# A change to a kernel

A Trainium2 kernel in raw Bass. Each change is traced through the code before it is run; then its result is given, and at the end why.

## The inputs

From the reference program:

~~~python
kernel_name = 'mk_conv_attn_hybrid_d4_conv_nchw512_r4_86b449'
~~~

The reference program's inputs, by name, type and shape:

~~~text
x: float32 [16, 128, 32, 32]
L0_conv_conv_w: float32 [128, 8, 3, 3]
L0_conv_bn1_gamma: float32 [128]
L0_conv_bn1_beta: float32 [128]
L0_conv_bn2_gamma: float32 [128]
L0_conv_bn2_beta: float32 [128]
L0_conv_prelu_a: float32 [128]
L1_conv_w_qkv: float32 [384, 128]
L1_conv_w_dw: float32 [384, 1, 5, 5]
L1_conv_w_pw: float32 [48, 8, 8]
L1_conv_w_proj: float32 [128, 256]
L1_conv_bn_gamma: float32 [128]
L1_conv_bn_beta: float32 [128]
L2_attn_wq_s: float32 [128, 128]
L2_attn_wk_s: float32 [128, 128]
L2_attn_wv_r: float32 [128, 32]
L2_attn_wq_r: float32 [128, 128]
L2_attn_wk_ret: float32 [16, 16]
L2_attn_w_out: float32 [128, 128]
L2_ffn_router_w: float32 [11, 128]
L2_ffn_W1: float32 [6, 128, 341]
L2_ffn_b1: float32 [6, 341]
L2_ffn_W2: float32 [6, 341, 128]
L2_ffn_b2: float32 [6, 128]
L3_attn_Wq: float32 [128, 4096]
L3_attn_bq: float32 [4096]
L3_attn_Wk: float32 [128, 1024]
L3_attn_bk: float32 [1024]
L3_attn_Wv: float32 [128, 1024]
L3_attn_bv: float32 [1024]
L3_attn_Wo: float32 [1024, 128]
L3_attn_bo: float32 [128]
L3_ffn_gate_w: float32 [1, 128, 8]
L3_ffn_experts: float32 [8, 128, 128]
~~~

## The kernel

This version passes the check below. Parts that the changes do not touch are left out, as marked.

~~~python
from contextlib import ExitStack
import concourse.bass as bass
from concourse import mybir
F32 = mybir.dt.float32
BF16 = mybir.dt.bfloat16
ALU = mybir.AluOpType
ACT = mybir.ActivationFunctionType
AX = mybir.AxisListType
C = 128
B = 16
HW = 32
N = HW * HW
T = B * N
CH = 512
NCH = T // CH
EPS = 1e-5
class Chain:
    def __init__(self, eng, sem, base=0):
        self.eng, self.sem, self.base, self.n = eng, sem, base, 0
# ... lines 20 to 33 left out
    def sb(self, name, shape, dt=F32):
        return self.ctx.enter_context(self.nc.sbuf_tensor(f"{self.tag}_{name}", shape, dt))
    def ps(self, name, shape, dt=F32):
        return self.ctx.enter_context(self.nc.psum_tensor(f"{self.tag}_{name}", shape, dt))
    def sem(self, name):
        self.sems.append(self.nc.alloc_semaphore(f"{self.tag}_{name}"))
        return self.sems[-1]
# ... lines 41 to 54 left out
        s = m.sem("step")
# ... lines 56 to 69 left out
def rsqrt_eps(g, step, K, out, var, eps):
    n = out.shape[-1]
    step(g.tensor_scalar(out, var, float(eps), None, ALU.add))
    step(g.tensor_tensor(out, out, K["neghalf"][:, 0:n], ALU.pow))
def phase_conv(nc, K, D, X):
# ... lines 75 to 78 left out
    with Mem(nc, "conv") as m:
        Y = m.sb("Y", [C, T])
        stats = K["stats"]
        mv = m.sb("mv", [C, B, 2])
        gmask = m.sb("gmask", [C, C])
        sm = m.sb("small", [C, 20, B])
# ... lines 85 to 103 left out
        mask_ready = m.sem("mask_ready")
        img_ready = m.sem("img_ready")
# ... lines 106 to 126 stand in the diff
                    g.dma_start(par[:, i:i + 1], col(D["L0_conv_" + name])).then_inc(par_in, 16)
                g.dma_start(wrow[:, :], D["conv_w"]).then_inc(par_in, 16)
# ... lines 129 to 138 left out
                rsqrt_eps(g, step, K, RG, VG, EPS)
# ... lines 140 to 147 left out
                rsqrt_eps(g, step, K, S2, V2, EPS)
                g.sem_inc(s2_ready, 1)
            @block.tensor
            def _(pe):
# ... lines 152 to 157 left out
                with pe.Fori(0, B // 2) as i:
                    for u in range(2):
                        pe.wait_ge(img_ready, 2 * i + u + 1)
                        for h in range(2):
                            pe.wait_ge(acc_saved, 4 * i + 2 * u + h - 1 + 2)
# ... lines 163 to 169 left out
            def _(v):
# ... lines 171 to 193 left out
                step(v.tensor_scalar(C0, C0, -1.0, None, ALU.mult))
# ... lines 195 to 198 left out
                step(v.tensor_mul(RV, RG, RG))
# ... lines 200 to 206 left out
                step(v.tensor_scalar(A1, RG, S1, None, ALU.mult))
                step(v.tensor_scalar(BB1, C0, M1, S1, ALU.subtract, ALU.mult))
                step(v.tensor_scalar(BB1, BB1, B1v, None, ALU.add))
# ... lines 210 to 224 left out
                step(v.tensor_reduce(SW, wrow[:, :], AX.X, ALU.add, apply_absolute_value=True))
# ... lines 226 to 228 left out
                with v.Fori(0, NCH // 2) as i:
                    for h in range(2):
                        v.wait_ge(acc_saved, 2 * i + h + 1 + 2)
                        v.bn_stats(stats[:, bass.ds(2 * i + h, 1), :],
                                   Y[:, bass.ds((2 * i + h) * CH, CH)]).then_inc(stat_done, 1)
                v.wait_ge(stat_done, NCH)
                step(v.bn_aggr(csum[:, :], stats[:, :, :]))
# ... lines 236 to 238 left out
                v.wait_ge(s2_ready, 1)
                step(v.tensor_mul(S2, S2, SW))
# ... lines 241 to 262 stand in the diff
                a.activation(wtap[:, :, :], wtap[:, :, :], ACT.Sign).then_inc(act, 1)
                a.wait_ge(coef1_ready, 1)
                a.wait_ge(border_ready, 2)
                a.sem_inc(acc_saved, 2)
                def signs(b, u):
                    a.activation(img[u][:, 1:HW + 1, 1:HW + 1],
                                 X[:, bass.ds(b * N, N)].rearrange("c (y x) -> c y x", x=HW), ACT.Sign,
                                 bias=sm[:, 9, bass.ds(b, 1)], scale=sm[:, 8, bass.ds(b, 1)]).then_inc(img_ready, 1)
                def save(b, h):
                    a.wait_ge(acc_ready, 2 * b + h + 1)
                    a.copy(Y[:, bass.ds(b * N + h * CH, CH)], acc[h][:, :]).then_inc(acc_saved, 1)
                signs(0, 0)
                signs(1, 1)
                with a.Fori(0, B // 2 - 1) as i:
                    for u in range(2):
                        save(2 * i + u, 0)
                        save(2 * i + u, 1)
                        signs(2 * i + u + 2, u)
# ... lines 281 to 307 stand in the diff
PATTERN = ((0, 0), (0, 1), (0, 2), (0, 3))
# ... lines 309 to 319 left out
def tap_weights(w_dw):
# ... lines 321 to 325 left out
    for g, (gy, gx) in enumerate(PLACES):
        for t, (py, px) in enumerate(PATTERN):
            y, x = gy + py, gx + px
            if 0 <= y < 5 and 0 <= x < 5 and (y, x) not in seen:
                seen.add((y, x))
                out[t, :, :, :, g] = w[:, :, :, y, x].transpose(2, 0, 1)
    for s, (y, x) in enumerate(SINGLES):
        seen.add((y, x))
# ... lines 334 to 336 left out
def wait_if(eng, sem, value):
    if not isinstance(value, int) or value > 0:
        eng.wait_ge(sem, value)
def over_batches(eng, batch):
    batch(0, 0, 0)
    batch(1, 1, 0)
    with eng.Fori(1, B // 2 - 1) as i:
        for u in range(2):
            batch(2 * i + u, u, 0)
    batch(B - 2, 0, 0)
    batch(B - 1, 1, 1)
# ... lines 348 to 350 left out
        23: [("vk", "base")]}
# ... lines 352 to 358 stand in the diff
    for g in range(TAP_SLOTS):
        yield g, [s for s in SLOT.get(g, ()) if not (last if "base" in s else first)]
def phase_linatt(nc, K, D, X):
    with Mem(nc, "la") as m:
# ... lines 363 to 368 left out
        dwq = m.sb("dwq", [C, N])
# ... lines 370 to 376 left out
        agg = m.sb("agg", [C, 2, N])
        q_base = [m.sb(f"qb{u}", [C, N]) for u in range(2)]
        q_agg = m.sb("qa", [C, N])
# ... lines 380 to 384 left out
        rec = m.sb("rec", [C, CH])
# ... lines 386 to 391 stand in the diff
        tp = [bank[:, :].rearrange("p (r c) -> p r c", c=C) for bank in rb]
        nb = [m.ps(f"nb{u}", [C, CH]) for u in range(2)]
# ... lines 394 to 399 stand in the diff
        rep_in = {p: m.sem(f"rep_in{p}") for p in (1, 2)}
# ... lines 401 to 407 left out
        y_out = [m.sem("y_out0"), m.sem("y_out1")]
# ... lines 409 to 416 left out
        def acc_project(b):
            return 12 * b - 6 if not isinstance(b, int) or b else 0
        def acc_aggregate(b, last):
            return 12 * b + (6 if last else 12)
        def tp_base(b):
            return 10 * b - 4 if not isinstance(b, int) or b else 0
        def tp_aggregate(b, last):
            return 10 * b + (6 if last else 12)
        def vk_base(b):
# ... lines 426 to 434 stand in the diff
                sp.dma_start(dwt[:, :, :, :], D["w_taps"]).then_inc(w_in, 16)
                sp.dma_start(taps[:, :], D["w_qtaps"]).then_inc(w_in, 16)
                def replicate(b, u):
                    for p in (1, 2):
                        sp.wait_ge(acc_saved, 12 * b + 2 * p if not isinstance(b, int) or b else 2 * p + 2)
                        for j in range(4):
# ... lines 441 to 447 stand in the diff
                g.memset(pad[0][:, :, :], 0.0).then_inc(pad_zero, 1)
# ... lines 449 to 461 left out
                g.sem_inc(const_ready, 1)
                with g.Fori(0, B) as b:
                    for h in range(2):
                        g.wait_ge(y_saved, 2 * b + h + 1)
                        g.dma_start(D["proj"][:, bass.ds(b * N + h * CH, CH)], y[h][:, :]).then_inc(y_out[h], 16)
                g.wait_ge(y_out[0], 16 * B)
                g.wait_ge(y_out[1], 16 * B)
# ... lines 469 to 478 stand in the diff
                        if c == 3 and isinstance(b, int) and b == 1:
                            pe.wait_ge(vk_saved, 1)
                        pe.matmul(acc[(c + 2) % 4][:, :], wqkv[:, p, :], X[:, bass.ds(b * N + h * CH, CH)],
# ... lines 482 to 485 left out
                def four_taps(b, n, c, g, last):
                    p, h = c // 2 + 1, c % 2
                    if g == 0 and c < 2:
                        if h == 0:
                            pe.wait_ge(rep_in[1], 256 * b + 256)
                        wait_if(pe, acc_saved, n if last else n + c - 3)
                    if g == NF - 1 and c == 1:
                        pe.wait_ge(rep_in[2], 256 * b + 256)
                        wait_if(pe, acc_saved, n)
                        if not isinstance(b, int) or b:
# ... lines 496 to 521 left out
                def queries(b, n, last):
                    pe.wait_ge(tap_done, TAPS * b + TAPS)
                    wait_if(pe, y_saved, 2 * b)
                    for h in range(2):
                        pe.wait_ge(acc_saved, n + 1 + h)
# ... lines 527 to 530 left out
                def work(step, b, u, last, n_acc):
                    kind = step[0]
                    base = "base" in step
                    if kind == "tp":
# ... lines 535 to 537 left out
                        if c == 0:
                            pe.wait_ge(acc_saved, (acc_project(b) if base else acc_aggregate(b, last)) + 6)
# ... lines 540 to 548 left out
                    elif kind == "vk":
                        tiles = 9 if base else 8
                        n = tp_base(b) if base else tp_aggregate(b, last)
                        pe.wait_ge(acc_saved, n_acc + 2 if base else n_acc)
# ... lines 553 to 557 left out
                    elif kind == "den":
                        pe.wait_ge(vk_saved, vk_aggregate(b, last) + 1)
                        pe.wait_ge(acc_saved, n_acc)
# ... lines 561 to 566 left out
                    elif kind == "nr":
                        h = step[1]
                        pe.wait_ge(rec_ready, b + 1)
                        if h == 0:
                            pe.wait_ge(tp_saved, tp_aggregate(b, True) + 4 if last or isinstance(b, int) and b == B - 2
# ... lines 572 to 585 left out
                    else:
                        h = step[1]
                        pe.wait_ge(o_ready, 4 * b + 2 * h + 2)
                        pe.wait_ge(acc_saved, n_acc + 1)
                        if h == 1:
                            pe.wait_ge(y_saved, 2 * b + 1)
                        pe.matmul(yp[:, :], wproj[:, 0, :], o[0][:, :], start=True, stop=False)
                        pe.matmul(yp[:, :], wproj[:, 1, :], o[1][:, :], start=False, stop=True).then_inc(y_mm, 1)
# ... lines 594 to 599 stand in the diff
                    n = acc_aggregate(b, last)
                    for i, steps in slot_work(isinstance(b, int) and b == 0, last):
                        taps_at(b, n, i, last)
                        for step in steps:
                            work(step, b + 1 if "base" in step else b - 1, 1 - u, False, n)
                    queries(b, n, last)
                over_batches(pe, batch)
                for step in OUTPUTS:
                    work(step, B - 1, 1, True, acc_aggregate(B - 1, True) + 4)
# ... lines 609 to 614 stand in the diff
                step(v.tensor_tensor(pwt[:, :, :, :].rearrange("p a j c -> p (a j) c"),
                                     pwt[:, :, :, :].rearrange("p a j c -> p (a j) c"),
# ... lines 617 to 622 left out
                v.sem_inc(wagg_ready, 1)
                step(v.memset(densel[:, :, :], 0.0))
# ... lines 625 to 630 stand in the diff
                    if kind == "vk":
                        w, s = (u, 0) if base else (2, 1)
# ... lines 633 to 639 left out
                    elif kind == "den":
                        v.wait_ge(den_ready, b + 1)
                        v.tensor_scalar(rec[:, :], dp[:, :], EPS_ATT, None, ALU.add).then_inc(den_read, 1)
# ... lines 643 to 651 left out
                def tap(b, u, t):
# ... lines 653 to 657 left out
                    else:
                        v.wait_ge(tap_done, TAPS * b + t)
                        v.scalar_tensor_tensor(out, image, taps[:, t:t + 1], out, ALU.mult, ALU.add).then_inc(tap_done, 1)
                def statistics(b):
                    for h in range(2):
                        v.wait_ge(y_saved, 2 * b + h + 1)
                        v.bn_stats(stats[:, bass.ds(2 * b + h, 1), :], y[h][:, :]).then_inc(y_stat, 1)
                for step in BASE_STEPS:
                    work(step, 0, 0, False)
                def batch(b, u, last):
                    first = isinstance(b, int) and b == 0
                    t = 0
                    for i, steps in slot_work(first, last):
                        for t in range(t, t + TAPS_AT.get(i, 0)):
                            tap(b, u, t)
# ... lines 673 to 678 stand in the diff
                for step in OUTPUTS:
                    work(step, B - 1, 1, True)
# ... lines 681 to 686 stand in the diff
                    for c in range(6):
                        p, h = divmod(c, 2)
                        if h == 0 and (not isinstance(b, int) or b >= 2):
# ... lines 690 to 695 left out
                        a.copy(interior(u, p, 16 * h, 16), acc[(c + 2) % 4][:, :].rearrange("c (y x) -> c y x", x=HW)).then_inc(acc_saved, 1)
                def chunk(b, c, last):
# ... lines 698 to 700 left out
                    if part == 2:
                        a.activation(q_agg[:, cols], acc[h][:, :], ACT.Relu).then_inc(acc_saved, 1)
                    else:
                        if h == 0:
                            wait_if(a, tp_ready, tp_aggregate(b - 1, False) + 2 * part + 2 if not isinstance(b, int) or b else 0)
                        a.copy(agg[:, part, cols], acc[c][:, :]).then_inc(acc_saved, 1)
                def work(step, b, last):
                    if step[0] == "tp":
# ... lines 709 to 714 left out
                        if p == 1:
                            a.activation(kT[:, lo:hi, :], tp[c % 2][:, 0:hi - lo, :], ACT.Relu).then_inc(tp_saved, 1)
# ... lines 717 to 724 left out
                    elif step[0] == "y":
# ... lines 726 to 728 left out
                        wait_if(a, y_out[h], 16 * b)
# ... lines 730 to 733 left out
                def batch(b, u, last):
                    if not last:
                        project(b + 1, 1 - u)
                    for i, steps in slot_work(isinstance(b, int) and b == 0, last):
                        for c in DRAIN_AT.get(i, ()):
# ... lines 739 to 744 stand in the diff
                for step in OUTPUTS:
                    work(step, B - 1, True)
def phase_linatt_norm(nc, K, D, X):
    with Mem(nc, "lan") as m:
        y = [m.sb(f"y{u}", [C, 2 * N]) for u in range(2)]
# ... lines 750 to 755 left out
        lin_ready, sum_ready = m.sem("lin_ready"), m.sem("sum_ready")
        pool, vec = m.sem("pool"), m.sem("vec")
        W = 2 * N
        NT = T // W
        with nc.Block() as block:
            @block.sync
            def _(sp):
                def load(k, u):
                    sp.dma_start(y[u][:, :], D["proj"][:, bass.ds(k * W, W)]).then_inc(y_in[u], 16)
                load(0, 0)
                load(1, 1)
                with sp.Fori(1, NT // 2) as i:
                    for u in range(2):
                        sp.wait_ge(sum_ready, 2 * i + u - 1)
# ... lines 770 to 779 left out
            def _(v):
                step = Chain(v, vec)
                step(v.bn_aggr(mv[:, :], K["stats"][:, :, :]))
# ... lines 783 to 789 left out
                with v.Fori(0, NT // 2) as i:
                    for u in range(2):
                        v.wait_ge(lin_ready, 2 * i + u + 1)
                        xb = X[:, bass.ds((2 * i + u) * W, W)]
                        v.tensor_add(xb, xb, y[u][:, :]).then_inc(sum_ready, 1)
            @block.scalar
            def _(a):
                a.wait_ge(coef_ready, 1)
                with a.Fori(0, NT // 2) as i:
                    for u in range(2):
                        a.wait_ge(y_in[u], 16 * i + 16)
                        a.activation(y[u][:, :], y[u][:, :], ACT.Identity, bias=T0, scale=S).then_inc(lin_ready, 1)
def over(eng, total, step, r=2, peel=1):
# ... lines 803 to 811 left out
class LayerNorm:
    def __init__(self, m, K, X, r=2):
        self.K, self.X, self.r = K, X, r
# ... lines 815 to 824 left out
    def sync(self, sp, n, u):
        wait_if(sp, self.front_ready, n - self.r + 1)
        sp.dma_start(self.xs[u][:, :], self.X[:, bass.ds(n * CH, CH)]).then_inc(self.staged[u], 16)
# ... lines 828 to 850 left out
    def gpsimd(self, g, n, u):
        g.wait_ge(self.mv_ready, n + 1)
        wait_if(g, self.xt_ready, n - self.r + 1)
        rstd, shift = self.ab[u][:, 0, :], self.ab[u][:, 1, :]
        g.tensor_tensor(rstd, self.mv[u][:, :, 1], self.K["eps"][:, :], ALU.add).then_inc(self.gp, 1)
# ... lines 856 to 858 left out
        g.tensor_tensor(shift, self.mv[u][:, :, 0], rstd, ALU.mult).then_inc(self.gp, 1)
        g.wait_ge(self.gp, 3 * n + 3)
        g.tensor_tensor(shift, shift, self.K["negone"][:, :], ALU.mult).then_inc(self.ab_ready, 1)
    def scalar(self, a, n, u, used=None):
# ... lines 863 to 866 left out
        for r in range(4):
            last = a.activation(self.xt[u][:, r, :], self.front[u][:, r, :], ACT.Identity,
                                bias=self.ab[u][:, 1, r:r + 1], scale=self.ab[u][:, 0, r:r + 1])
# ... lines 870 to 882 left out
def phase_attn_prep(nc, K, D, X):
    R = 4
    with Mem(nc, "ap") as m:
# ... lines 886 to 903 left out
        with nc.Block() as block:
            @block.sync
            def _(sp):
# ... lines 907 to 909 left out
                def store(k, w, last):
# ... lines 911 to 914 left out
                    sp.dma_start(D["u"][:, bass.ds(4 * k, 4), :], us[w][:, :, :]).then_inc(u_out[w], 16)
                over(sp, NCH, store, R)
                for w in range(R):
                    sp.wait_ge(z_out[w], 16 * NCH // R)
                    sp.wait_ge(u_out[w], 16 * NCH // R)
# ... lines 920 to 930 left out
                def step(n, w, last):
                    ln.gpsimd(g, n, w % 2)
                    if not isinstance(n, int) or n > 1:
                        lows(n - 2, (w - 2) % R)
# ... lines 935 to 943 left out
                def step(n, u, last):
                    ln.tensor_back(pe, n, u)
                    if ahead(n):
                        ln.tensor_front(pe, n + 2, u)
                    pe.wait_ge(ln.saved, n + 1)
                    for z, w in enumerate((wq, wk)):
                        wait_if(pe, left1, 2 * n - 1 + z)
                        pe.matmul(pz[z][:, :], w[:, :], xc[u][:, :], start=True, stop=True).then_inc(z_ready, 1)
                    for h in range(2):
                        wait_if(pe, uv_saved, 2 * n - 1 + h)
                        for r in range(2):
                            k = 2 * h + r
                            done = pe.matmul(puv[h][:, r, :], xc[u][:, k * C:(k + 1) * C], wuv[:, :], start=True, stop=True)
                        done.then_inc(uv_ready, 1)
# ... lines 958 to 969 left out
                def step(n, w, last):
                    u = w % 2
                    wait_if(v, uv_ready, 2 * n - 2)
                    ln.vector_save(v, n, xc[u][:, :])
                    if not isinstance(n, int) or n > 0:
                        results(n - 1, (w - 1) % R)
                    if ahead(n):
                        ln.vector_stats(v, n + 2, u)
# ... lines 978 to 992 left out
            def _(a):
                def step(n, w, last):
                    if not isinstance(n, int) or n > 0:
                        mids(n - 1, (w - 1) % R)
                    if not last:
                        ln.scalar(a, n + 1, (w + 1) % 2)
                    if ahead(n, 3):
                        ln.sync(a, n + 3, (w + 1) % 2)
                    for z in range(2):
                        a.wait_ge(z_ready, 2 * n + z + 1)
                        wait_if(a, z_out[w], 16 // R * (n - w))
                        a.activation(part[w][:, z, 0, :], pz[z][:, :], ACT.Copy, scale=SCALE if z == 0 else 1.0).then_inc(high, 1)
# ... lines 1005 to 1025 left out
SUM_AT = (30, 14)
# ... lines 1027 to 1050 left out
def phase_attn(nc, K, D, X):
# ... lines 1052 to 1056 left out
    with Mem(nc, "at") as m:
# ... lines 1058 to 1061 left out
        sums = m.sb("sums", [C, 4, CH])
# ... lines 1063 to 1078 left out
        w_in, const_ready = m.sem("w_in"), m.sem("const_ready")
# ... lines 1080 to 1097 left out
        def side_at(b, what, last=False):
# ... lines 1099 to 1121 left out
        with nc.Block() as block:
            @block.sync
            def _(sp):
# ... lines 1125 to 1136 left out
                def values_of(b, u):
                    sp.dma_start(rvt[u][:, :, :], D["u"][:, bass.ds(8 * b, 8), C:C + RVW]).then_inc(rv_in[u], 16)
                def search_of(b, h):
                    sp.dma_start(ub[h][:, :, :], D["u"][:, bass.ds(8 * b + 4 * h, 4), 0:C]).then_inc(u_in[h], 16)
# ... lines 1141 to 1170 left out
            def _(g):
                for u in range(2):
                    g.memset(ko[u][KQ:KM, :, :], 1.0).then_inc(const_ready, 1)
                def pair(b, i):
# ... lines 1175 to 1177 left out
                    g.tensor_tensor(pairs[i % 2][:, :, :], P[a][:, :, :], P[a + 1][:, :, :], ALU.add).then_inc(pair_done, 1)
                def retrieve(b, h, part, tokens):
# ... lines 1180 to 1199 left out
                    elif part == 3:
                        g.wait_ge(e_ready, 2 * b + h + 1)
                        g.tensor_tensor(sm1[:, :], sim[:, :, 0], sim[:, :, 1], ALU.add).then_inc(esum_ready, 1)
# ... lines 1203 to 1230 left out
            def _(pe):
                pe.wait_ge(w_in, 16)
                pe.wait_ge(const_ready, 2)
                def fill(w, b, u, free, bank):
                    wait_if(pe, side_saved, free)
                    kind = w[0]
                    if kind == "max":
                        s, rest = divmod(w[1], 16)
# ... lines 1239 to 1260 left out
                def score(b, u, k, i):
                    g, j = divmod(k, 8)
                    half, quad = divmod(g, 2)
# ... lines 1264 to 1319 left out
            def _(v):
                def drain(w, b, u, at, bank):
# ... lines 1322 to 1356 left out
                    else:
                        xb = X[:, bass.ds((b - 1) * N + w[1] * CH, CH)]
# ... lines 1359 to 1383 left out
            def _(a):
# ... lines 1385 to 1393 left out
                def save(b, g, what):
                    half, quad = divmod(g, 2)
# ... lines 1396 to 1429 left out
def phase_norm(nc, K, X, Y, tag, tokens=None):
# ... lines 1431 to 1443 left out
                def step(n, u, last):
                    if tokens is None:
                        ln.scalar(a, n, u)
                        return
                    wait_if(a, tok_out[u], 16 // R * (n - u))
                    ln.scalar(a, n, u)
                    a.wait_ge(ln.xt_ready, n + 1)
                    a.dma_start(tokens[bass.ds(n * CH, CH), :].rearrange("(r p) c -> p r c", p=C), ln.xt[u][:, :, :])\
                     .then_inc(tok_out[u], 16)
# ... lines 1453 to 1458 left out
                def step(n, u, last):
                    ln.tensor_back(pe, n, u)
                    if ahead(n, R):
                        ln.tensor_front(pe, n + R, u)
# ... lines 1463 to 1467 left out
                def step(n, u, last):
                    ln.vector_save(v, n, Y[:, bass.ds(n * CH, CH)])
                    if ahead(n, R):
                        ln.vector_stats(v, n + R, u)
# ... lines 1472 to 1477 left out
FT = 16
# ... lines 1479 to 1575 left out
def phase_ffn(nc, K, D, X, Y, wcol, b2w):
    R = 4
    LEAD = 2
    with Mem(nc, "ff") as m:
# ... lines 1580 to 1589 left out
        with nc.Block() as block:
# ... lines 1591 to 1596 left out
            def _(pe):
                pe.wait_ge(w_in, 48)
                def up(b, j):
                    wait_if(pe, h_ready, ITEMS * b + j - R + 1)
                    half, f = divmod(j, FT)
                    pe.matmul(ph[j % R][:, :], w1[:, f, :], Y[:, bass.ds(b * N + half * CH, CH)],
                              start=True, stop=True).then_inc(h_mm, 1)
                def batch(b, u, last):
                    pe.wait_ge(w2_ready, b + 1)
                    for j in range(ITEMS):
                        half, f = divmod(j, FT)
                        if j + LEAD < ITEMS:
                            up(b, j + LEAD)
                        elif not last:
                            up(b + 1, j + LEAD - ITEMS)
                        if f == 0:
                            wait_if(pe, x_ready, 2 * b + half - 1)
                        pe.wait_ge(h_ready, ITEMS * b + j + 1)
                        done = pe.matmul(po[half][:, :], w2s[u][:, f, :], hs[j % R][:, :],
                                         start=(f == 0), stop=(f == FT - 1)).then_inc(h_used, 1)
# ... lines 1617 to 1620 left out
            def _(a):
                a.wait_ge(w_in, 48)
                def batch(b, u, last):
                    for j in range(ITEMS):
                        a.wait_ge(h_mm, ITEMS * b + j + 1)
                        wait_if(a, h_used, ITEMS * b + j - R + 1)
                        a.activation(hs[j % R][:, :], ph[j % R][:, :], ACT.Gelu,
                                     bias=b1[:, j % FT:j % FT + 1]).then_inc(h_ready, 1)
                over_batches(a, batch)
            @block.vector
            def _(v):
                v.wait_ge(w_in, 48)
                def scale(b, u):
# ... lines 1634 to 1636 left out
                def batch(b, u, last):
                    for half in range(2):
                        v.wait_ge(h_used, ITEMS * b + FT * (half + 1))
                        xb = X[:, bass.ds(b * N + half * CH, CH)]
                        v.scalar_tensor_tensor(xb, po[half][:, :], b2w[:, bass.ds(b, 1)], xb, ALU.add, ALU.add)\
                         .then_inc(x_ready, 1)
                        if half == 0 and not last:
                            scale(b + 1, 1 - u)
# ... lines 1645 to 1648 left out
def phase_gqa(nc, K, D, X, Y):
    GH = G8 * H4
    TL = N // C
    with Mem(nc, "gq") as m:
# ... lines 1653 to 1670 left out
        bias = [m.sb(f"bias{u}", [C, 1]) for u in range(2)]
# ... lines 1672 to 1685 left out
        with nc.Block() as block:
            @block.sync
            def _(sp):
# ... lines 1689 to 1692 left out
                def step(b, u, last):
                    wait_if(sp, s_mm, b - 1)
                    sp.dma_start(ys[u][:, :], Y[:, bass.ds(b * N, N)]).then_inc(y_in[u], 16)
                over(sp, B, step)
            @block.tensor
            def _(pe):
# ... lines 1699 to 1723 left out
                def sums(b):
                    pe.wait_ge(w_ready, b + 1)
                    pe.matmul(pws[:, :, :], K["ones"][:, :], sc[:, :, :], start=True, stop=True).then_inc(ws_mm, 1)
# ... lines 1727 to 1729 left out
                def step(b, u, last):
                    if not isinstance(b, int) or b + 2 < B:
                        scores(b + 2, u)
                    pe.wait_ge(a_ready, b + 1)
                    for h in range(2):
                        wait_if(pe, x_ready, 2 * b - 1 + h)
                        pe.matmul(po[h][:, :], A[u][:, :], Y[:, bass.ds(b * N + h * CH, CH)], start=True, stop=True).then_inc(o_mm, 1)
                    if not last:
                        sums(b + 1)
                over(pe, B, step)
            @block.scalar
            def _(a):
                with a.Fori(0, B) as b:
                    a.wait_ge(sub_ready2, b + 1)
                    a.activation(sc[:, :, :], sc[:, :, :], ACT.Exp, scale=C ** -0.5).then_inc(e_ready, 1)
            @block.vector
            def _(v):
# ... lines 1747 to 1802 left out
                def step(b, u, last):
                    st = Chain(v, dstep, NW * b + FIRST)
                    if not last:
                        below_max(b + 1, st)
                    mixing(b, u, st)
                    if not last:
                        weights(b + 1, st)
                        assert st.n == NW
                    for h in range(2):
                        v.wait_ge(o_mm, 2 * b + h + 1)
                        xb = X[:, bass.ds(b * N + h * CH, CH)]
                        v.scalar_tensor_tensor(xb, po[h][:, :], bias[u][:, :], xb, ALU.add, ALU.add).then_inc(x_ready, 1)
# ... lines 1815 to 1820 left out
def phase_route(nc, K, D, Y, ids, places, ws):
    with Mem(nc, "sk") as m:
# ... lines 1823 to 1843 left out
        before = m.sb("before", [C, E8, NT])
# ... lines 1845 to 1857 left out
        g_in, const_ready, pool = m.sem("g_in"), m.sem("const_ready"), m.sem("pool")
# ... lines 1859 to 1873 left out
        with nc.Block() as block:
            @block.sync
            def _(sp):
                sp.wait_ge(const_ready, 1)
                for j in range(4):
                    sp.dma_start(gw[:, j, 32 * j:32 * j + E8], D["gate_w"]).then_inc(g_in, 16)
                sp.wait_ge(const_ready, 2)
# ... lines 1881 to 1885 left out
            def _(g):
                step = Chain(g, pool)
                step(g.memset(gw[:, :, :], 0.0))
                g.sem_inc(const_ready, 1)
# ... lines 1890 to 1897 left out
                g.sem_inc(const_ready, 1)
            @block.tensor
            def _(pe):
                pe.wait_ge(g_in, 64)
                pe.wait_ge(const_ready, 2)
                def step(n, u, last):
                    wait_if(pe, g_copied, n - 1)
                    for j in range(4):
                        done = pe.matmul(pp[u][:, :, :].rearrange("p t e -> p (t e)"), gw[:, j, :],
                                         Y[:, bass.ds((4 * n + j) * CH, CH)], start=(j == 0), stop=(j == 3))
                    done.then_inc(g_mm, 1)
                    if not isinstance(n, int) or n:
                        tokens(n - 1, 1 - u)
# ... lines 1911 to 1950 left out
                def step(n, u, last):
                    a.wait_ge(g_mm, n + 1)
                    wait_if(a, g_tp, n - 1)
                    a.copy(gT[u][:, :], pp[u][:, :, :].rearrange("p t e -> p (t e)")).then_inc(g_copied, 1)
# ... lines 1955 to 2056 left out
def phase_experts(nc, K, D, X, ids, places, ws):
    TI = N // C
    with Mem(nc, "ex") as m:
# ... lines 2060 to 2072 left out
        with nc.Block() as block:
            @block.gpsimd
            def _(g):
# ... lines 2076 to 2078 left out
                for e in range(E8):
# ... lines 2080 to 2082 left out
                    g.indirect_dma_start(D["res"], bass.IndirectOffsetOnAxis(ap=places[:, e:e + 1], axis=0), give[:, e, :], None,
                                         compute_op=ALU.add).then_inc(added, 16)
# ... lines 2085 to 2088 left out
                def step(b, u, last):
                    wait_if(sp, x_mm, 2 * b - 6)
                    sp.dma_start(rows[u][:, :, :], D["res"].rearrange("(p t) c -> p t c", p=C)[:, bass.ds(b * TI, TI), :])\
                      .then_inc(rows_in[u], 16)
# ... lines 2093 to 2104 left out
                def step(b, u, last):
                    pe.wait_ge(rows_in[u], 4 * (b - u) + 16)
                    for h in range(2):
                        wait_if(pe, x_ready, 2 * b + h - 3)
                        for r in range(4):
                            done = pe.transpose(px[u % 2][h][:, r, :], rows[u][:, 4 * h + r, :], K["ident"][:, :])
                        done.then_inc(x_mm, 1)
                over(pe, B, step, 4)
            @block.vector
            def _(v):
# ... lines 2115 to 2120 left out
                def step(b, u, last):
                    for h in range(2):
                        v.wait_ge(x_mm, 2 * b + h + 1)
                        xb = X[:, bass.ds(b * N + h * CH, CH)]
                        v.tensor_tensor(xb, xb, px[u][h][:, :, :].rearrange("p r c -> p (r c)"), ALU.add).then_inc(x_ready, 1)
                over(v, B, step)
            @block.scalar
            def _(a):
                def step(b, u, last):
                    a.wait_ge(x_ready, 2 * b + 2)
                    a.dma_start(D["out"][bass.ds(b, 1)].rearrange("o c n -> c (o n)"), X[:, bass.ds(b * N, N)]).then_inc(out[u], 16)
# ... lines 2132 to 2134 left out
def build(nc, D):
    with ExitStack() as ctx:
        def sb(name, shape, dt=F32):
            return ctx.enter_context(nc.sbuf_tensor(name, shape, dt))
# ... lines 2139 to 2146 stand in the diff
        D["res"] = nc.dram_tensor("res", [T, C], F32).ap()
        D["u"] = nc.dram_tensor("u", [C, T // C, C + RVW], F32).ap()
# ... lines 2149 to 2154 left out
        with Mem(nc, "ffn") as m:
            Y = m.sb("Y", [C, T])
            wcol, b2w = m.sb("wcol", [C, FT, B]), m.sb("b2w", [C, B])
            phase_norm(nc, K, X, Y, "n2")
            phase_router(nc, K, D, Y, wcol, b2w)
            phase_ffn(nc, K, D, X, Y, wcol, b2w)
        with Mem(nc, "gqa") as m:
            Y = m.sb("Y", [C, T])
            phase_norm(nc, K, X, Y, "n3")
            phase_gqa(nc, K, D, X, Y)
        with Mem(nc, "moe") as m:
            Y = m.sb("Y", [C, T])
            ids, places = (m.sb(x, [C, E8], mybir.dt.int32) for x in ("ids", "places"))
            ws = m.sb("ws", [C, E8])
            phase_norm(nc, K, X, Y, "n4", D["tokens"])
            phase_route(nc, K, D, Y, ids, places, ws)
            phase_experts(nc, K, D, X, ids, places, ws)
def layout(inputs):
# ... lines 2173 to 2175 left out
    out = {"x": x["x"].reshape(B, C, N),
# ... lines 2177 to 2190 left out
    out["wq_rT"] = x["L2_attn_wq_r"].T
    out["wk_retT"] = np.tile(x["L2_attn_wk_ret"].T, (8, 8))
# ... lines 2193 to 2216 left out
    arrays, D = {}, {}
    for name, a in data.items():
        arrays[f"in_{name}_dram"] = a
        D[name] = nc.dram_tensor(f"in_{name}_dram", a.shape, mybir.dt.from_np(a.dtype), kind="ExternalInput").ap()
# ... lines 2221 to 2224 left out
~~~

## The check

Each version is built for the chip and then run in the instruction-level simulator with its race detector on. The run must end, and the outputs must be finite and agree with the reference within bounds. A version can fail by a data race, a semaphore race, a deadlock, NaN or inf, wrong values, a read of memory that it has not written, or a refusal by the build. The simulator fills memory that was never written with NaN and refuses most reads of bytes that still belong to an earlier tile.

## Change 1, to the kernel above

~~~diff
--- before.py
+++ after.py
@@ -106,21 +106,23 @@
         acc_ready, stat_done, acc_saved = m.sem("acc_ready"), m.sem("stat_done"), m.sem("acc_saved")
         wsig_ready = m.sem("wsig_ready")
         border_ready = m.sem("border_ready")
-        coef2_ready = m.sem("coef2_ready")
-        lin_ready, sum_ready, negpart_ready = m.sem("lin_ready"), m.sem("sum_ready"), m.sem("negpart_ready")
-        res_ready = m.sem("res_ready")
-        negpart = [m.sb(f"negpart{u}", [C, N]) for u in range(2)]
+        y_out = m.sem("y_out")
         G1, B1v, G2, B2v, PA = (par[:, i:i + 1] for i in range(5))
         MEAN, VAR = mv[:, :, 0], mv[:, :, 1]
         MG, VG, DEV, T0, RG, RDEV, RV, C0, A1, BB1, T2, T1 = (sm[:, i, :] for i in range(12))
         M1, V1, S1, MC, VC, S2, SW, WM, WV, WR, V2, T2C, TC, ONEMA = (cv[:, i:i + 1] for i in range(14))
         csum = m.sb("csum", [C, 2])
+        resid = K["resid"]
         with nc.Block() as block:
             @block.sync
             def _(sp):
                 for q in range(4):
                     sp.dma_start(X[:, q * 4 * N:(q + 1) * 4 * N].rearrange("c (b n) -> c b n", n=N),
                                  D["x"][4 * q:4 * q + 4].rearrange("b c n -> c b n")).then_inc(x_in[q], 16)
+                with sp.Fori(0, B) as b:
+                    sp.wait_ge(acc_saved, 2 * b + 4)
+                    sp.dma_start(D["conv"][:, bass.ds(b * N, N)], Y[:, bass.ds(b * N, N)]).then_inc(y_out, 16)
+                sp.wait_ge(y_out, 16 * B)
             @block.gpsimd
             def _(g):
                 for i, name in enumerate(("bn1_gamma", "bn1_beta", "bn2_gamma", "bn2_beta", "prelu_a")):
@@ -241,22 +243,10 @@
                 step(v.tensor_mul(S2, S2, G2))
                 step(v.tensor_mul(TC, csum[:, 0:1], S2))
                 step(v.tensor_sub(T2C, B2v, TC))
-                step(v.tensor_scalar(ONEMA, PA, -1.0, 1.0, ALU.mult, ALU.add))
-                step(v.tensor_scalar(T2, C0, T2C, None, ALU.add))
-                v.sem_inc(coef2_ready, 1)
-                with v.Fori(0, B // 2) as i:
-                    for u in range(2):
-                        b = 2 * i + u
-                        xb, yb = X[:, bass.ds(b * N, N)], Y[:, bass.ds(b * N, N)]
-                        v.wait_ge(lin_ready, b + 1)
-                        v.scalar_tensor_tensor(yb, xb, sm[:, 4, bass.ds(b, 1)], yb, ALU.mult, ALU.add)\
-                         .then_inc(sum_ready, 1)
-                        v.wait_ge(sum_ready, 2 * b + 1)
-                        v.tensor_add(xb, xb, yb).then_inc(sum_ready, 1)
-                        v.wait_ge(sum_ready, 2 * b + 2)
-                        v.wait_ge(negpart_ready, b + 1)
-                        v.scalar_tensor_tensor(xb, negpart[u][:, :], ONEMA, xb, ALU.mult, ALU.add)\
-                         .then_inc(res_ready, 1)
+                step(v.tensor_scalar(resid[:, 2 * B:2 * B + 1], PA, -1.0, 1.0, ALU.mult, ALU.add))
+                step(v.tensor_copy(resid[:, 2 * B + 1:2 * B + 2], S2))
+                step(v.tensor_scalar(resid[:, B:2 * B], C0, T2C, None, ALU.add))
+                step(v.tensor_copy(resid[:, 0:B], RG))
             @block.scalar
             def _(a):
                 a.wait_ge(par_in, 7 * 16)
@@ -281,27 +271,6 @@
                 for b in (B - 2, B - 1):
                     save(b, 0)
                     save(b, 1)
-                a.wait_ge(coef2_ready, 1)
-                def affine(b):
-                    yb = Y[:, bass.ds(b * N, N)]
-                    a.activation(yb, yb, ACT.Identity, bias=sm[:, 10, bass.ds(b, 1)], scale=S2).then_inc(lin_ready, 1)
-                def negative_part(b, u):
-                    a.wait_ge(sum_ready, 2 * b + 1)
-                    a.activation(negpart[u][:, :], Y[:, bass.ds(b * N, N)], ACT.Relu, scale=-1.0)\
-                     .then_inc(negpart_ready, 1)
-                affine(0)
-                affine(1)
-                for b in (0, 1):
-                    negative_part(b, b)
-                    affine(b + 2)
-                with a.Fori(1, B // 2 - 1) as i:
-                    for u in range(2):
-                        a.wait_ge(res_ready, 2 * i + u - 1)
-                        negative_part(2 * i + u, u)
-                        affine(2 * i + u + 2)
-                for b in (B - 2, B - 1):
-                    a.wait_ge(res_ready, b - 1)
-                    negative_part(b, b % 2)
 HD = 8
 PARTS = 3
 SIDE = 36
@@ -352,7 +321,8 @@
 BASE_STEPS = [s for g in sorted(SLOT) for s in SLOT[g] if "base" in s]
 OUTPUTS = [s for g in sorted(SLOT) for s in SLOT[g] if "base" not in s]
 TAPS = 25
-TAPS_AT = {4: 12, 6: 1, 12: 5, 17: 6, 21: 1}
+TAPS_AT = {4: 12, 6: 1, 12: 5, 17: 4, 19: 2, 21: 1}
+LINEAR_AT, SUM_AT, REST_AT = 7, 18, 20
 DRAIN_AT = {FIRST_SINGLE + len(SINGLES) - 1: (0, 1), TAP_SLOTS - NF - 1: (2,), TAP_SLOTS - 1: (3,)}
 assert sum(TAPS_AT.values()) == TAPS
 def slot_work(first, last):
@@ -386,6 +356,8 @@
         recs = [m.sb(f"recs{u}", [C, CH]) for u in range(2)]
         o = [m.sb(f"o{u}", [C, CH]) for u in range(2)]
         y = [m.sb(f"y{u}", [C, CH]) for u in range(2)]
+        res = [m.sb(f"res{h}", [C, CH]) for h in range(2)]
+        resid = K["resid"]
         stats = K["stats"]
         acc = [m.ps(f"acc{u}", [C, CH]) for u in range(4)]
         rb = [m.ps(f"rb{u}", [C, CH]) for u in range(2)]
@@ -394,6 +366,8 @@
         vkp = {"agg": acc[3], "base": acc[1]}
         dp, yp = acc[2], acc[0]
         w_in = m.sem("w_in")
+        res_in = [m.sem(f"res_in{h}") for h in range(2)]
+        linear, summed, negative, x_final = (m.sem(x) for x in ("linear", "summed", "negative", "x_final"))
         pool, vec = m.sem("pool"), m.sem("vec")
         const_ready, pad_zero, wagg_ready = m.sem("const_ready"), m.sem("pad_zero"), m.sem("wagg_ready")
         acc_ready, acc_saved = m.sem("acc_ready"), m.sem("acc_saved")
@@ -426,9 +400,16 @@
             return 2 * b - 1 if not isinstance(b, int) or b else 0
         def vk_aggregate(b, last):
             return 2 * b + (1 if last else 2)
+        def unfinished(b):
+            return not isinstance(b, int) or b + 2 < B
         with nc.Block() as block:
             @block.sync
             def _(sp):
+                def residual(b):
+                    for h in range(2):
+                        wait_if(sp, x_final, 2 * b + h - 1)
+                        sp.dma_start(res[h][:, :], D["conv"][:, bass.ds(b * N + h * CH, CH)]).then_inc(res_in[h], 16)
+                residual(0)
                 sp.dma_start(wqkv[:, :, :], D["w_qkvT"]).then_inc(w_in, 16)
                 sp.dma_start(wproj[:, :, :], D["w_projT"]).then_inc(w_in, 16)
                 sp.dma_start(pwt[:, :, :, :], D["w_pwT"]).then_inc(w_in, 16)
@@ -441,7 +422,12 @@
                             for t in range(4):
                                 sp.dma_start(rep[32 * t:32 * t + 32, p - 1, j, :],
                                              pad[u][32 * j:32 * j + 32, p, SHIFTS[t]:SHIFTS[t] + REP]).then_inc(rep_in[p], 16)
-                over_batches(sp, lambda b, u, last: replicate(b, u))
+                def batch(b, u, last):
+                    replicate(b, u)
+                    if unfinished(b):
+                        residual(b + 2)
+                residual(1)
+                over_batches(sp, batch)
             @block.gpsimd
             def _(g):
                 step = Chain(g, pool)
@@ -469,10 +455,9 @@
             @block.tensor
             def _(pe):
                 pe.wait_ge(w_in, 80)
-                pe.wait_ge(wagg_ready, 1)
-                pe.wait_ge(const_ready, 1)
                 def project(b):
                     n = acc_project(b)
+                    pe.wait_ge(x_final, 2 * b + 2)
                     for c in range(6):
                         p, h = divmod(c, 2)
                         wait_if(pe, acc_saved, n + c - 3)
@@ -594,6 +579,8 @@
                 project(0)
                 for step in BASE_STEPS:
                     work(step, 0, 0, False, 4)
+                pe.wait_ge(wagg_ready, 1)
+                pe.wait_ge(const_ready, 1)
                 def batch(b, u, last):
                     if not last:
                         project(b + 1)
@@ -609,6 +596,23 @@
             @block.vector
             def _(v):
                 step = Chain(v, vec)
+                def half(b, h):
+                    return X[:, bass.ds(b * N + h * CH, CH)]
+                def sums(b):
+                    for h in range(2):
+                        v.wait_ge(linear, 2 * b + h + 1)
+                        v.scalar_tensor_tensor(res[h][:, :], half(b, h), resid[:, bass.ds(b, 1)], res[h][:, :], ALU.mult, ALU.add)\
+                         .then_inc(summed, 1)
+                    for h in range(2):
+                        v.wait_ge(summed, 4 * b + h + 1)
+                        v.tensor_tensor(half(b, h), half(b, h), res[h][:, :], ALU.add).then_inc(summed, 1)
+                def rest(b):
+                    for h in range(2):
+                        v.wait_ge(negative, 2 * b + h + 1)
+                        v.scalar_tensor_tensor(half(b, h), res[h][:, :], resid[:, 2 * B:2 * B + 1], half(b, h), ALU.mult, ALU.add)\
+                         .then_inc(x_final, 1)
+                sums(0)
+                rest(0)
                 v.wait_ge(w_in, 80)
                 step(v.reduce_sum(mask32[:, :], K["mask8"][:, :].rearrange("p (t c) -> p c t", t=4), AX.X))
                 step(v.tensor_tensor(wpq[:, :], pwt[:, 0, :, :].rearrange("p j c -> p (j c)"), K["mask8"][:, :], ALU.mult))
@@ -625,6 +629,8 @@
                 for s in range(2):
                     step(v.tensor_copy(densel[:, s, 16 * s:16 * s + 16], K["mask8"][:, 0:C:HD]))
                 v.wait_ge(const_ready, 1)
+                sums(1)
+                rest(1)
                 def work(step, b, u, last):
                     kind = step[0]
                     base = "base" in step
@@ -673,6 +679,10 @@
                         t += i in TAPS_AT
                         for step in steps:
                             work(step, b + 1 if "base" in step else b - 1, 1 - u, False)
+                        if i == SUM_AT and unfinished(b):
+                            sums(b + 2)
+                        if i == REST_AT and unfinished(b):
+                            rest(b + 2)
                     if not first:
                         statistics(b - 1)
                 over_batches(v, batch)
@@ -681,6 +691,18 @@
                 statistics(B - 1)
             @block.scalar
             def _(a):
+                def lines(b):
+                    for h in range(2):
+                        a.wait_ge(res_in[h], 16 * b + 16)
+                        a.activation(res[h][:, :], res[h][:, :], ACT.Identity, bias=resid[:, bass.ds(B + b, 1)],
+                                     scale=resid[:, 2 * B + 1:2 * B + 2]).then_inc(linear, 1)
+                def negatives(b):
+                    for h in range(2):
+                        a.wait_ge(summed, 4 * b + h + 3)
+                        a.activation(res[h][:, :], res[h][:, :], ACT.Relu, scale=-1.0).then_inc(negative, 1)
+                for b in range(2):
+                    lines(b)
+                    negatives(b)
                 a.wait_ge(pad_zero, 2)
                 def project(b, u):
                     n = acc_project(b)
@@ -739,6 +761,10 @@
                             chunk(b, c, last)
                         for step in steps:
                             work(step, b + 1 if "base" in step else b - 1, False)
+                        if i == LINEAR_AT and unfinished(b):
+                            lines(b + 2)
+                        if i == REST_AT and unfinished(b):
+                            negatives(b + 2)
                     for c in (4, 5):
                         chunk(b, c, last)
                 over_batches(a, batch)
@@ -2139,8 +2165,9 @@
         K = {"ident": sb("ident", [C, C]), "ones": sb("ones", [C, C]),
              "neghalf": sb("neghalf", [C, C]), "mask8": sb("mask8", [C, C]),
              "eps": sb("eps", [C, 4]), "negone": sb("negone", [C, 4]),
-             "stats": sb("bnstats", [C, NCH, 6])}
+             "stats": sb("bnstats", [C, NCH, 6]), "resid": sb("resid", [C, 2 * B + 2])}
         X = sb("X", [C, T])
+        D["conv"] = nc.dram_tensor("conv", [C, T], F32).ap()
         D["proj"] = nc.dram_tensor("proj", [C, T], F32).ap()
         D["qk"] = nc.dram_tensor("qk", [2, 3, C, T], BF16).ap()
         D["tokens"] = nc.dram_tensor("tokens", [T, C], F32).ap()
~~~

### Trace

1. Hunks in order.
 - Conv setup: drops `coef2_ready`, `lin_ready`, `sum_ready`, `negpart_ready`, `res_ready` and `negpart`; adds `y_out` and `resid = K["resid"]`.
 - Conv sync: stores Y to `D["conv"]`.
 - Conv vector: writes four column ranges of `resid` and drops the residual loop.
 - Conv scalar: drops `affine` and `negative_part`.
 - Constants: `TAPS_AT` changes; `LINEAR_AT, SUM_AT, REST_AT = 7, 18, 20` is new at module level.
 - Linatt setup: adds `res`, semaphores `res_in`, `linear`, `summed`, `negative`, `x_final`, and `unfinished`.
 - Linatt sync: `residual(0)`, `residual(1)`, then `residual(b + 2)` per batch.
 - Linatt tensor: waits on `x_final`; the `wagg_ready` and `const_ready` waits move after the base steps.
 - Linatt vector and scalar: `sums`/`rest` and `lines`/`negatives`, twice in the prologue and then at slots.
 - Build: `resid` [C, 34] fp32 (136 bytes) and DRAM `conv`.

2. Is the Y store ordered after the saves? `a.sem_inc(acc_saved, 2)` gives 2, and each `save` adds 1. Batch b is complete at 2 + 2b + 2 = 2b + 4, which is exactly the wait: 4 for b=0, 18 for b=7, 34 for b=15. Several stores share `y_out`, but the only wait is for the total 16*B = 256, so no partial count can mislead it. The bn_stats instructions only read Y alongside.

3. Does `resid` carry the old numbers? Old scale S2, bias C0 + T2C, multiplier `sm[:, 4]` (RG is index 4) and 1 - a go to columns 33, 16:32, 0:16 and 32. `lines` reads `B + b` and `2 * B + 1`; `sums` reads b; `rest` reads `2 * B`. They match. Operands are [C,1] fp32 in SBUF, legal on both engines. The formula y + (1-a)*relu(-y) is unchanged.

4. Prologue, b=0. `residual(0)` has wait values -1 and 0, so both loads issue. Scalar waits `res_in` 16 and raises `linear` to 1, 2. Vector waits those values and raises `summed` to 1, 2; the additions wait 1 and 2 and raise it to 3, 4. `negatives(0)` waits 3 and 4, so `res[h]` has been read before it is overwritten. `rest(0)` waits `negative` 1, 2 and raises `x_final` to 1, 2. The same-engine read of X after write is covered through `summed` then `negative`.

5. Prologue, b=1. `residual(1)` waits `x_final` 1 and 2, reached without `w_in`, and the weight loads issue ahead of it. Each `res_in[h]` has only one load in flight. Vector reaches `sums(1)` after `const_ready`; `summed` becomes 8 and `x_final` 4. The gpsimd lines before `const_ready` are partly left out, so nothing is claimed about their waits.

6. Do the moved PE waits expose weights or constants? `project(0)` uses `wqkv` (covered by `w_in` 80) and X (covered by `x_final` 2). Its c=4 matmul needs `acc_saved` 1. Scalar cannot save before `negatives(1)`, which needs `summed` from `sums(1)`, issued after vector's `wagg_ready` increment and its `const_ready` wait. Every base step reading a saved image therefore already follows both.

7. Tap counts: 12 + 1 + 5 + 4 + 2 + 1 = 25. At slot 17 t runs 18 to 21 and becomes 22; slot 18 is absent and leaves it; slot 19 covers 22 and 23; slot 21 covers 24. The assertion holds.

8. Sync in the loop: batch 0 calls `residual(2)`, waiting `x_final` 3 and 4, which the prologue has supplied. Batch b=7 waits 17 and 18, intended from `rest(8)` in batch 6. Batches 14 and 15 have `unfinished` false; the Fori covers b=2 to 13, loading up to 15. `replicate(0)` needs only `project(0)` saves. The ring of `res` is sound if vector and scalar perform their slot work.

9. Do the slots match? Scalar in batch 0 at `i == LINEAR_AT` (7) runs `lines(2)`, waiting `res_in` 48; `linear` reaches 6. Vector tests `if i == SUM_AT and unfinished(b): sums(b + 2)`. Which value has `SUM_AT` when this runs? The new line gives 18 at import. Further down the same module, unindented before `def phase_attn`, stands `SUM_AT = (30, 14)`. `phase_linatt` reads the global when called from `build`, after the whole module has been executed. No local `SUM_AT` is printed in `phase_linatt`. The value there is the tuple (30, 14), and an integer i never equals a tuple.

10. Follow it. In batch 0 vector passes slot 18 without `sums(2)`. `REST_AT` is still 20; slot 23 appears in `SLOT`, so slot 20 exists. Vector enters `rest(2)` and waits `negative` 2*2+0+1 = 5, while `negative` stands at 4. Scalar at slot 20 enters `negatives(2)` and waits `summed` 4*2+0+3 = 11, while `summed` stands at 8. The only instructions raising `summed` are in `sums`, now unreachable after the prologue. Vector waits for scalar and scalar waits for a vector instruction never emitted. Neither wait can be met on any schedule.

11. Is `phase_attn` harmed in turn? It reads the tuple defined last, as before, so its own use is intact. PE and gpsimd stall behind the two stopped engines: PE can get no further than `queries(0)` at the latest, since that needs `tap_done` 25, and vector stops after 24 taps.

12. Does the intended design hide a second cycle? With `sums` absent this is moot. Space: 4 KiB for `res` in linatt and 136 bytes overall, while conv loses 8 KiB; the linatt total cannot be formed from printed lines.

13. Weighing: no race was found in the prologue, conv store or PE change. The name `SUM_AT` is overwritten before use, and batch 0 of linear attention stops with `summed` at 8 against 11 and `negative` at 4 against 5. The forecast is a hang, certain on every schedule, with a build refusal over space only a remote alternative.

Verdict before the run: it deadlocks (chance of passing: 3 in 100).

### Result

The version deadlocked.

~~~text
DeadlockException: Deadlock detected!
simulate(): machine quiescent with 59 timeline(s) still parked — deadlock:
  core 0 I-1217: parked on SemWait { wait: SyncWait { sync_type: semaphore, id: 118, ant_name: Some("la_tp_saved"), wait_mode: sem_ge_imm, wait_value: Some(12), wait_reg: None }, receive_overhead_ns: 29 }
  core 0 I-25306: parked on SemWait { wait: SyncWait { sync_type: semaphore, id: 130, ant_name: Some("la_y_saved"), wait_mode: sem_ge_reg, wait_value: None, wait_reg: Some("Pool_tmp_947") }, receive_overhead_ns: 8 }
  core 0 I-3053: parked on SemWait { wait: SyncWait { sync_type: semaphore, id: 105, ant_name: Some("la_negative"), wait_mode: sem_ge_imm, wait_value: Some(5), wait_reg: None }, receive_overhead_ns: 7 }
[cut]
~~~

## Trying a fix

Step 9 found this fault and step 10 its stall: `la_negative` parked at 5 is the vector engine in `rest(2)`, since `SUM_AT` is `(30, 14)` at the call. The other end, `summed` 11, is in the cut part of the message. The slot number needs its own global name.

~~~diff
--- before.py
+++ after.py
@@ -323,5 +323,5 @@
 TAPS = 25
 TAPS_AT = {4: 12, 6: 1, 12: 5, 17: 4, 19: 2, 21: 1}
-LINEAR_AT, SUM_AT, REST_AT = 7, 18, 20
+LINEAR_AT, RESID_SUM_AT, REST_AT = 7, 18, 20
 DRAIN_AT = {FIRST_SINGLE + len(SINGLES) - 1: (0, 1), TAP_SLOTS - NF - 1: (2,), TAP_SLOTS - 1: (3,)}
 assert sum(TAPS_AT.values()) == TAPS
@@ -680,5 +680,5 @@
                         for step in steps:
                             work(step, b + 1 if "base" in step else b - 1, 1 - u, False)
-                        if i == SUM_AT and unfinished(b):
+                        if i == RESID_SUM_AT and unfinished(b):
                             sums(b + 2)
                         if i == REST_AT and unfinished(b):
~~~

Slot 18 now emits `sums(2)`: `linear` 5 and 6 come from slot 7, `summed` reaches 12, and `negatives(2)` and `rest(2)` follow at slot 20. In batch b the load of b + 2 waits at most `x_final` 2b + 4, already supplied by `rest(b + 1)`, so no cycle shows in the ring. The build already accepted the space. What remains is a hidden race or cycle through left-out slot waits in the steady loop, never yet run. Chance of passing: 87 in 100.

The patched version passed the check.

The run confirms that the rename alone, two lines, lets the program end with correct values, and it found no race or cycle in the steady loop; it was not run on a chip. This cures the fault: `sums(b + 2)` is emitted at slot 18. No wait is added, and no overlap or part of the change is given up. The printed lines show no second binding of `LINEAR_AT` or `REST_AT`, so nothing else needs mending there.

## Why change 1 failed

The deciding rule is Python's name lookup, read from the code: a function reads a module global when it is called, so the last binding made while the module loads is the one it sees. Before the change no printed line of `phase_linatt` tested `SUM_AT`.

A chip would hang as well: the increments are absent from the instruction stream, and the Trainium skill's page on debugging hangs lists unsatisfiable semaphore waits as a usual cause. Not run.

The trace in hindsight. The forecast was right, by the real cause. Step 9 decided it, and step 10 gave the wait values that follow. Step 5 left gpsimd's lines before `const_ready` open; the parked wait of `rest(2)` shows that the prologue got past them. Step 10 inferred slot 20 from slot 23 in `SLOT`, and the same parked wait shows that `rest(2)` was emitted. Step 12 left a second cycle and the space total open; the failing version was built and simulated, which closes the space, and the patched version ran to the end, which closes the cycle.

To carry over. When a change adds module-level constants to a long kernel file, search the whole file for another binding of each name, since functions called after loading read the last one. Then recount any semaphore whose increments depend on a test of that constant.
